# Target-number narrowing moved from the vector engine to GpSimd, and gather pacing relaxed for the early edge groups

A Trainium2 kernel in raw Bass, reviewed for correctness before it was run.

## The reference

~~~python
import numpy as np
import jax
import jax.numpy as jnp
def _softmax(x, axis=-1):
    return jax.nn.softmax(x, axis=axis)
def _gelu(x):
    return jax.nn.gelu(x, approximate=True)
def _silu(x):
    return jax.nn.silu(x)
def _sigmoid(x):
    return jax.nn.sigmoid(x)
def _layernorm(x, axis=-1, eps=1e-05):
    m = jnp.mean(x, axis=axis, keepdims=True)
    v = jnp.var(x, axis=axis, keepdims=True)
    return (x - m) / jnp.sqrt(v + eps)
def _scatter_add(tgt, idx, src, axis=0):
    return tgt.at[idx].add(src)
def _segment_sum(src, seg, n):
    return jax.ops.segment_sum(src, seg, n)
kernel_name = 'mk_gps_d1_gnn_r32_48c606'
def setup_inputs(seed: int=0):
    np.random.seed(seed)
    _w = jnp.asarray
    def _rec_inputs():
        import jax
        import jax.numpy as jnp
        _gk = jax.random.key(seed)
        x = -0.0003713 + 1 * jax.random.normal(jax.random.fold_in(_gk, 1), (3125, 256), jnp.float32)
        src = jax.random.randint(jax.random.fold_in(_gk, 2), (50000,), 0, 3125, jnp.int32)
        dst = jax.random.randint(jax.random.fold_in(_gk, 3), (50000,), 0, 3125, jnp.int32)
        _o = jnp.argsort(dst, stable=True)
        src = src[_o]
        dst = dst[_o]
        return (x, src, dst)
    x, src, dst = _rec_inputs()
    def _L0_gnn_setup():
        import jax, jax.numpy as jnp
        import numpy as np
        N = 50000
        E = 25000
        F_IN = 256
        K = 8
        F_OUT = 32
        NEG_SLOPE = 0.2
        key = jax.random.key(seed)
        k1, k2, k3, k4, k5, k6 = jax.random.split(key, 6)
        x = jax.random.normal(k1, (N, F_IN), dtype=jnp.float32)
        edge_index = jax.random.randint(k2, (2, E), 0, N, dtype=jnp.int64)
        W = jax.random.normal(k3, (F_IN, K * F_OUT), dtype=jnp.float32) * (2.0 / (F_IN + K * F_OUT)) ** 0.5
        b = jax.random.uniform(k4, (K * F_OUT,), dtype=jnp.float32)
        a_src = jax.random.normal(k5, (1, K, F_OUT), dtype=jnp.float32) * (2.0 / (K * F_OUT + 1)) ** 0.5
        a_trg = jax.random.normal(k6, (1, K, F_OUT), dtype=jnp.float32) * (2.0 / (K * F_OUT + 1)) ** 0.5
        return {'x': x, 'edge_index': edge_index, 'W': W, 'b': b, 'a_src': a_src, 'a_trg': a_trg}
    _L0_gnn_all = _L0_gnn_setup()
    _L0_gnn_in = {k: v for k, v in _L0_gnn_all.items() if k in ('W', 'b', 'a_src', 'a_trg')}
    del _L0_gnn_all
    def _L0_mix_setup():
        import jax, jax.numpy as jnp
        import numpy as np
        C_CURV = 1.0
        MIN_NORM = 1e-15
        BALL_EPS = 1e-05
        ATT_EPS = 1e-15
        DIM = 32
        def _norm(x):
            return jnp.clip(jnp.linalg.norm(x, axis=-1, keepdims=True), MIN_NORM)
        def proj(x, c):
            maxnorm = (1.0 - BALL_EPS) / jnp.sqrt(c)
            n = _norm(x)
            return jnp.where(n > maxnorm, x / n * maxnorm, x)
        def expmap0(u, c):
            sc = jnp.sqrt(c)
            n = _norm(u)
            return jnp.tanh(sc * n) * u / (sc * n)
        def logmap0(p, c):
            sc = jnp.sqrt(c)
            n = _norm(p)
            return jnp.arctanh(jnp.clip(sc * n, -1.0 + 1e-07, 1.0 - 1e-07)) * p / (sc * n)
        def mobius_add(x, y, c):
            x2 = jnp.sum(x * x, -1, keepdims=True)
            y2 = jnp.sum(y * y, -1, keepdims=True)
            xy = jnp.sum(x * y, -1, keepdims=True)
            num = (1 + 2 * c * xy + c * y2) * x + (1 - c * x2) * y
            den = 1 + 2 * c * xy + c * c * x2 * y2
            return num / jnp.clip(den, MIN_NORM)
        def conv1d(x, w, pad, groups=1):
            return jax.lax.conv_general_dilated(x, w, (1,), [(pad, pad)], dimension_numbers=('NCH', 'OIH', 'NCH'), feature_group_count=groups)
        def batchnorm(x, gamma, beta):
            mean = jnp.mean(x, axis=(0, 2), keepdims=True)
            var = jnp.var(x, axis=(0, 2), keepdims=True)
            xn = (x - mean) * jax.lax.rsqrt(var + 1e-05)
            return gamma[None, :, None] * xn + beta[None, :, None]
        def _reference_tuple_inner(x, w_qkv, bn_gamma, bn_beta, w_dw, w_pw, w_res, b_res):
            c = C_CURV
            h = logmap0(proj(x, c), c)
            h = jnp.transpose(h, (1, 2, 0))
            h = conv1d(h, w_qkv, pad=2)
            h = batchnorm(h, bn_gamma, bn_beta)
            h = jax.nn.relu(jnp.transpose(h, (2, 0, 1)))
            qkv = proj(expmap0(h, c), c)
            t = jnp.transpose(logmap0(proj(qkv, c), c), (1, 2, 0))
            s = conv1d(t, w_dw, pad=2, groups=t.shape[1])
            s = conv1d(s, w_pw, pad=0, groups=t.shape[1] // DIM)
            cat = jnp.concatenate([t, s], axis=1)
            ai = proj(expmap0(jnp.transpose(cat, (2, 0, 1)), c), c)
            t2 = logmap0(proj(ai, c), c)
            L, N, C2 = t2.shape
            g = C2 // (3 * DIM)
            qkv3 = jnp.transpose(t2, (1, 2, 0)).reshape(N, g, 3 * DIM, L)
            q, k, v = jnp.split(qkv3, 3, axis=2)
            q = jax.nn.relu(q)
            k = jax.nn.relu(k)
            vk = jnp.einsum('ngdl,ngel->ngde', v, k)
            out = jnp.einsum('ngde,ngdl->ngdl', vk, q)
            out = out / (jnp.sum(v, -1, keepdims=True) + ATT_EPS)
            out = jnp.transpose(out.reshape(N, g * DIM, L), (2, 0, 1))
            fx_h = proj(expmap0(out, c), c)
            ft = jnp.transpose(logmap0(proj(fx_h, c), c), (1, 2, 0))
            ft = conv1d(ft, w_res, pad=0) + b_res[None, :, None]
            fx = proj(expmap0(jnp.transpose(ft, (2, 0, 1)), c), c)
            residual = mobius_add(fx, x, c)
            return (fx, residual)
        key = jax.random.key(seed)
        ks = jax.random.split(key, 6)
        L, N, C, TD = (64, 16, 256, 256)
        x = jax.random.normal(ks[0], (L, N, C), jnp.float32) * 0.05
        w_qkv = jax.random.normal(ks[1], (3 * TD, C, 5), jnp.float32) / np.sqrt(C * 5)
        bn_gamma = jnp.ones((3 * TD,), jnp.float32)
        bn_beta = jnp.zeros((3 * TD,), jnp.float32)
        w_dw = jax.random.normal(ks[2], (3 * TD, 1, 5), jnp.float32) / np.sqrt(5.0)
        w_pw = jax.random.normal(ks[3], (3 * TD, DIM, 1), jnp.float32) / np.sqrt(DIM)
        w_res = jax.random.normal(ks[4], (C, 2 * TD, 1), jnp.float32) / np.sqrt(2 * TD)
        b_res = jnp.zeros((C,), jnp.float32)
        return {'x': x, 'w_qkv': w_qkv, 'bn_gamma': bn_gamma, 'bn_beta': bn_beta, 'w_dw': w_dw, 'w_pw': w_pw, 'w_res': w_res, 'b_res': b_res}
    _L0_mix_all = _L0_mix_setup()
    _L0_mix_in = {k: v for k, v in _L0_mix_all.items() if k in ('w_qkv', 'bn_gamma', 'bn_beta', 'w_dw', 'w_pw', 'w_res', 'b_res')}
    del _L0_mix_all
    def _L0_ffn_setup():
        import jax, jax.numpy as jnp
        import numpy as np
        BN_EPS = 0.001
        def _bn(h, g, b, m, v):
            return g * (h - m) * jax.lax.rsqrt(v + BN_EPS) + b
        key = jax.random.key(seed)
        ks = jax.random.split(key, 8)
        B, F, Df = (256, 64, 256)
        E, H, D = (8, 256, 256)
        s1 = 1.0 / np.sqrt(Df)
        s2 = 1.0 / np.sqrt(H)
        return {'x': jax.random.normal(ks[0], (B, F, Df), jnp.float32), 'Wr': jax.random.normal(ks[1], (Df, E), jnp.float32) * s1, 'br': jnp.zeros((E,), jnp.float32), 'W1': jax.random.normal(ks[2], (E, Df, H), jnp.float32) * s1, 'b1': jnp.zeros((E, H), jnp.float32), 'g1': jnp.ones((E, H), jnp.float32), 'be1': jnp.zeros((E, H), jnp.float32), 'm1': jnp.zeros((E, H), jnp.float32), 'v1': jnp.ones((E, H), jnp.float32), 'W2': jax.random.normal(ks[3], (E, H, H), jnp.float32) * s2, 'b2': jnp.zeros((E, H), jnp.float32), 'g2': jnp.ones((E, H), jnp.float32), 'be2': jnp.zeros((E, H), jnp.float32), 'm2': jnp.zeros((E, H), jnp.float32), 'v2': jnp.ones((E, H), jnp.float32), 'Wo': jax.random.normal(ks[4], (E, H, D), jnp.float32) * s2, 'bo': jnp.zeros((E, D), jnp.float32)}
    _L0_ffn_all = _L0_ffn_setup()
    _L0_ffn_in = {k: v for k, v in _L0_ffn_all.items() if k in ('Wr', 'br', 'W1', 'b1', 'g1', 'be1', 'm1', 'v1', 'W2', 'b2', 'g2', 'be2', 'm2', 'v2', 'Wo', 'bo')}
    del _L0_ffn_all
    return {'x': x, 'src': src, 'dst': dst, 'L0_gnn_W': _L0_gnn_in['W'], 'L0_gnn_b': _L0_gnn_in['b'], 'L0_gnn_a_src': _L0_gnn_in['a_src'], 'L0_gnn_a_trg': _L0_gnn_in['a_trg'], 'L0_mix_w_qkv': _L0_mix_in['w_qkv'], 'L0_mix_bn_gamma': _L0_mix_in['bn_gamma'], 'L0_mix_bn_beta': _L0_mix_in['bn_beta'], 'L0_mix_w_dw': _L0_mix_in['w_dw'], 'L0_mix_w_pw': _L0_mix_in['w_pw'], 'L0_mix_w_res': _L0_mix_in['w_res'], 'L0_mix_b_res': _L0_mix_in['b_res'], 'L0_ffn_Wr': _L0_ffn_in['Wr'], 'L0_ffn_br': _L0_ffn_in['br'], 'L0_ffn_W1': _L0_ffn_in['W1'], 'L0_ffn_b1': _L0_ffn_in['b1'], 'L0_ffn_g1': _L0_ffn_in['g1'], 'L0_ffn_be1': _L0_ffn_in['be1'], 'L0_ffn_m1': _L0_ffn_in['m1'], 'L0_ffn_v1': _L0_ffn_in['v1'], 'L0_ffn_W2': _L0_ffn_in['W2'], 'L0_ffn_b2': _L0_ffn_in['b2'], 'L0_ffn_g2': _L0_ffn_in['g2'], 'L0_ffn_be2': _L0_ffn_in['be2'], 'L0_ffn_m2': _L0_ffn_in['m2'], 'L0_ffn_v2': _L0_ffn_in['v2'], 'L0_ffn_Wo': _L0_ffn_in['Wo'], 'L0_ffn_bo': _L0_ffn_in['bo']}
def reference(x, src, dst, L0_gnn_W, L0_gnn_b, L0_gnn_a_src, L0_gnn_a_trg, L0_mix_w_qkv, L0_mix_bn_gamma, L0_mix_bn_beta, L0_mix_w_dw, L0_mix_w_pw, L0_mix_w_res, L0_mix_b_res, L0_ffn_Wr, L0_ffn_br, L0_ffn_W1, L0_ffn_b1, L0_ffn_g1, L0_ffn_be1, L0_ffn_m1, L0_ffn_v1, L0_ffn_W2, L0_ffn_b2, L0_ffn_g2, L0_ffn_be2, L0_ffn_m2, L0_ffn_v2, L0_ffn_Wo, L0_ffn_bo):
    import jax
    import jax.numpy as jnp
    def _L0_gnn_ref(x, edge_index, W, b, a_src, a_trg):
        import jax, jax.numpy as jnp
        import numpy as np
        N = 50000
        E = 25000
        F_IN = 256
        K = 8
        F_OUT = 32
        NEG_SLOPE = 0.2
        n = x.shape[0]
        loops = jnp.arange(n, dtype=edge_index.dtype)
        src = jnp.concatenate([edge_index[0], loops])
        trg = jnp.concatenate([edge_index[1], loops])
        h_prime = (x @ W + b).reshape(n, K, F_OUT)
        h_src = jnp.sum(h_prime * a_src, axis=2)
        h_trg = jnp.sum(h_prime * a_trg, axis=2)
        e = h_src[src] + h_trg[trg]
        e = jax.nn.leaky_relu(e, negative_slope=NEG_SLOPE)
        e = e - jnp.max(e)
        exp_e = jnp.exp(e)
        denom = jax.ops.segment_sum(exp_e, trg, num_segments=n)
        alpha = exp_e / (denom[trg] + 1e-10)
        msg = h_prime[src] * alpha[:, :, None]
        out = jax.ops.segment_sum(msg, trg, num_segments=n)
        return out.reshape(n, K * F_OUT)
    def _L0_mix_ref(x, w_qkv, bn_gamma, bn_beta, w_dw, w_pw, w_res, b_res):
        import jax, jax.numpy as jnp
        import numpy as np
        C_CURV = 1.0
        MIN_NORM = 1e-15
        BALL_EPS = 1e-05
        ATT_EPS = 1e-15
        DIM = 32
        def _norm(x):
            return jnp.clip(jnp.linalg.norm(x, axis=-1, keepdims=True), MIN_NORM)
        def proj(x, c):
            maxnorm = (1.0 - BALL_EPS) / jnp.sqrt(c)
            n = _norm(x)
            return jnp.where(n > maxnorm, x / n * maxnorm, x)
        def expmap0(u, c):
            sc = jnp.sqrt(c)
            n = _norm(u)
            return jnp.tanh(sc * n) * u / (sc * n)
        def logmap0(p, c):
            sc = jnp.sqrt(c)
            n = _norm(p)
            return jnp.arctanh(jnp.clip(sc * n, -1.0 + 1e-07, 1.0 - 1e-07)) * p / (sc * n)
        def mobius_add(x, y, c):
            x2 = jnp.sum(x * x, -1, keepdims=True)
            y2 = jnp.sum(y * y, -1, keepdims=True)
            xy = jnp.sum(x * y, -1, keepdims=True)
            num = (1 + 2 * c * xy + c * y2) * x + (1 - c * x2) * y
            den = 1 + 2 * c * xy + c * c * x2 * y2
            return num / jnp.clip(den, MIN_NORM)
        def conv1d(x, w, pad, groups=1):
            return jax.lax.conv_general_dilated(x, w, (1,), [(pad, pad)], dimension_numbers=('NCH', 'OIH', 'NCH'), feature_group_count=groups)
        def batchnorm(x, gamma, beta):
            mean = jnp.mean(x, axis=(0, 2), keepdims=True)
            var = jnp.var(x, axis=(0, 2), keepdims=True)
            xn = (x - mean) * jax.lax.rsqrt(var + 1e-05)
            return gamma[None, :, None] * xn + beta[None, :, None]
        def _reference_tuple_inner(x, w_qkv, bn_gamma, bn_beta, w_dw, w_pw, w_res, b_res):
            c = C_CURV
            h = logmap0(proj(x, c), c)
            h = jnp.transpose(h, (1, 2, 0))
            h = conv1d(h, w_qkv, pad=2)
            h = batchnorm(h, bn_gamma, bn_beta)
            h = jax.nn.relu(jnp.transpose(h, (2, 0, 1)))
            qkv = proj(expmap0(h, c), c)
            t = jnp.transpose(logmap0(proj(qkv, c), c), (1, 2, 0))
            s = conv1d(t, w_dw, pad=2, groups=t.shape[1])
            s = conv1d(s, w_pw, pad=0, groups=t.shape[1] // DIM)
            cat = jnp.concatenate([t, s], axis=1)
            ai = proj(expmap0(jnp.transpose(cat, (2, 0, 1)), c), c)
            t2 = logmap0(proj(ai, c), c)
            L, N, C2 = t2.shape
            g = C2 // (3 * DIM)
            qkv3 = jnp.transpose(t2, (1, 2, 0)).reshape(N, g, 3 * DIM, L)
            q, k, v = jnp.split(qkv3, 3, axis=2)
            q = jax.nn.relu(q)
            k = jax.nn.relu(k)
            vk = jnp.einsum('ngdl,ngel->ngde', v, k)
            out = jnp.einsum('ngde,ngdl->ngdl', vk, q)
            out = out / (jnp.sum(v, -1, keepdims=True) + ATT_EPS)
            out = jnp.transpose(out.reshape(N, g * DIM, L), (2, 0, 1))
            fx_h = proj(expmap0(out, c), c)
            ft = jnp.transpose(logmap0(proj(fx_h, c), c), (1, 2, 0))
            ft = conv1d(ft, w_res, pad=0) + b_res[None, :, None]
            fx = proj(expmap0(jnp.transpose(ft, (2, 0, 1)), c), c)
            residual = mobius_add(fx, x, c)
            return (fx, residual)
        return _reference_tuple_inner(x, w_qkv, bn_gamma, bn_beta, w_dw, w_pw, w_res, b_res)[0]
    def _L0_ffn_ref(x, Wr, br, W1, b1, g1, be1, m1, v1, W2, b2, g2, be2, m2, v2, Wo, bo):
        import jax, jax.numpy as jnp
        import numpy as np
        BN_EPS = 0.001
        def _bn(h, g, b, m, v):
            return g * (h - m) * jax.lax.rsqrt(v + BN_EPS) + b
        feat = jnp.mean(x, axis=0)
        w = jax.nn.softmax(feat @ Wr + br, axis=-1)
        h = jnp.einsum('bfd,edh->bfeh', x, W1) + b1
        h = jax.nn.relu(_bn(h, g1, be1, m1, v1))
        h = jnp.einsum('bfeh,ehk->bfek', h, W2) + b2
        h = jax.nn.relu(_bn(h, g2, be2, m2, v2))
        y = jnp.einsum('bfeh,ehd->bfed', h, Wo) + bo
        return jnp.einsum('bfed,fe->bfd', y, w)
    edge_index = jnp.stack([src, dst])
    xn = _layernorm(x, axis=-1)
    x = x + _L0_gnn_ref(xn, edge_index, L0_gnn_W, L0_gnn_b, L0_gnn_a_src, L0_gnn_a_trg) + _L0_mix_ref(xn[None], L0_mix_w_qkv, L0_mix_bn_gamma, L0_mix_bn_beta, L0_mix_w_dw, L0_mix_w_pw, L0_mix_w_res, L0_mix_b_res)[0]
    x = x + _L0_ffn_ref(_layernorm(x, axis=-1)[None], L0_ffn_Wr, L0_ffn_br, L0_ffn_W1, L0_ffn_b1, L0_ffn_g1, L0_ffn_be1, L0_ffn_m1, L0_ffn_v1, L0_ffn_W2, L0_ffn_b2, L0_ffn_g2, L0_ffn_be2, L0_ffn_m2, L0_ffn_v2, L0_ffn_Wo, L0_ffn_bo)[0]
    return x
_drawn_inputs = setup_inputs
def setup_inputs(seed=0):
    import zlib
    import numpy as np
    out = dict(_drawn_inputs(seed))
    spreads = {'L0_mix_bn_gamma': (1.0, 0.6),
     'L0_mix_bn_beta': (0.0, 0.562),
     'L0_mix_b_res': (0.0, 0.43),
     'L0_ffn_br': (0.0, 0.1),
     'L0_ffn_b1': (0.0, 0.381),
     'L0_ffn_g1': (1.0, 0.2),
     'L0_ffn_be1': (0.0, 0.376),
     'L0_ffn_m1': (0.0, 0.364),
     'L0_ffn_v1': (1.0, 0.6),
     'L0_ffn_b2': (0.0, 0.27),
     'L0_ffn_g2': (1.0, 0.2),
     'L0_ffn_be2': (0.0, 0.28),
     'L0_ffn_m2': (0.0, 0.28),
     'L0_ffn_v2': (1.0, 0.6),
     'L0_ffn_bo': (0.0, 0.1)}
    factors = {'L0_mix_w_dw': 8.0, 'L0_mix_w_pw': 8.0}
    for name, (base, spread) in spreads.items():
        noise = np.random.default_rng([zlib.crc32(name.encode()), seed]).standard_normal(out[name].shape)
        drawn = base * np.exp(spread * noise) if base else spread * noise
        out[name] = jnp.asarray(drawn.astype(out[name].dtype))
    for name, factor in factors.items():
        out[name] = (out[name] * factor).astype(out[name].dtype)
    return out
~~~

## The kernel before

This version passed the check below.

Parts that the change does not touch are left out, as marked.

~~~python
import itertools
import math
from contextlib import ExitStack
import numpy as np
import concourse.bass as bass
from concourse import mybir
F32 = mybir.dt.float32
F32R = mybir.dt.float32r
BF16 = mybir.dt.bfloat16
I32 = mybir.dt.int32
I16 = mybir.dt.int16
ALU = mybir.AluOpType
ACT = mybir.ActivationFunctionType
AX = mybir.AxisListType
P = 128
N = 3125
E = 50000
F = 256
KC = F // P
H = 8
DH = F // H
NT = -(-N // P)
LASTN = N - (NT - 1) * P
EVEN_ROWS = LASTN // 16 * 16
NPAD = NT * P
HW = F + 2 * H
ROW = F + H
XP = F + 2
C2 = 768
MC = C2 // P
OC = 512
NX = 8
LN_EPS, BN_EPS, FBN_EPS, ATT_EPS, GAT_EPS = 1e-5, 1e-5, 1e-3, 1e-15, 1e-10
MIN_NORM = 1e-15
MAXNORM = float(np.float32(1.0 - 1e-5))
ATANH_MAX = math.atanh(MAXNORM)
SLOPE = 0.2
EC = 12
EG = EC * P
NG = -(-E // EG)
LASTE = E - (NG - 1) * EG
REST, PART = divmod(LASTE, P)
CHUNKS = [EC] * (NG - 1) + [-(-LASTE // P)]
TSHIFT = P.bit_length() - 1
PAD_DST = -1000000
SLOTS = 5
ROUNDS = 3 * -(-NT // 2)
EXPS = ROW
ROWC = 384
XT = 8
MIX0 = 2
CUT = 18
LEAD = 2
AHEAD = 8
ROW_PARTS = [(0, 8), (8, 16), (16, NT)]
TURNED = 8
LEADING = 2
STATS_AT = {3: 1, 10: 2}
ROOTS_AT = {5: 1, 12: 2}
TARGETS_IN = 20
PARTS = 3
XS = 4
BLOCKS = 7
BLOCK_TILES = [NT // BLOCKS + (i < NT % BLOCKS) for i in range(BLOCKS)]
FIRST_TILE = [sum(BLOCK_TILES[:b]) for b in range(BLOCKS)]
STEPS = [(e, i) for i in range(BLOCKS) for e in range(2)] + [(e, i) for e in range(2, NX) for i in range(BLOCKS)]
RAMP = 2 * BLOCKS
SHARE = RAMP + 1
FIRST_STEP = {e: STEPS.index((e, 0)) for e in range(NX)}
LAST_STEP = {e: STEPS.index((e, BLOCKS - 1)) for e in range(NX)}
SPLIT = {FIRST_STEP[e] - 2 + m: (e, m) for e in range(2, NX) for m in range(3)}
HALVES = [[(t, min(2, FIRST_TILE[b] + BLOCK_TILES[b] - t)) for t in range(FIRST_TILE[b], FIRST_TILE[b] + BLOCK_TILES[b], 2)]
          for b in range(BLOCKS)]
NA = 16
QUADS = [[[t for t in (start + q, start + 4 + q) if t < NT] for q in range(2)]
         for octet in range(0, NT, 8) for start in (octet, octet + 2) if start < NT]
QUADS = [[tiles for tiles in quad if tiles] for quad in QUADS]
SHARE_SUMS, SHARE_TILES = [0], [0]
# ... lines 79 to 81 left out
WIDE = SHARE + len(QUADS) + 1
PIECES = HALVES[0] + list(zip(FIRST_TILE[1:], BLOCK_TILES[1:]))
STRIP = 32
STRIPS = P // STRIP
TURNS = -(-NT // STRIPS)
MAXB = 512
# ... lines 88 to 93 left out
PIECES_TO = [0]
# ... lines 95 to 108 left out
def program(nc, a, out):
    with ExitStack() as ctx:
        def sb(name, shape, dt=F32):
            return ctx.enter_context(nc.sbuf_tensor(name, shape, dt))
        def sem(name):
            return ctx.enter_context(nc.semaphore(name))
        table = nc.dram_tensor("projected_rows", [NPAD, ROW], F32, kind="Internal").ap()
        dst16 = nc.dram_tensor("targets16", [NG * EG], I16, kind="Internal").ap()
        bank = [ctx.enter_context(nc.psum_tensor(f"bank{i}", [P, 512], F32)) for i in range(8)]
        b_q, b_k, b_v, b_o, b_z, b_hte = bank[:6]
        b_seg = bank[6:8]
        with ExitStack() as late:
            def late_sb(name, columns_, dt=F32R):
                return late.enter_context(nc.sbuf_tensor(name, [P, columns_], dt))
# ... lines 123 to 131 left out
            ew_all = late_sb("ew", 2 * 2 * 3 * KC * F)
            late_sb("under_slots", (SLOTS + 1) * EC * ROW - 2 * KC * NPAD - 2 * 2 * 3 * KC * F, F32)
            hid_all = [late_sb(f"hid{i}", KC * MAXB, F32) for i in range(2)]
            hil_all = [late_sb(f"hil{i}", KC * MAXB) for i in range(4)]
            late_sb("under_x", 2 * KC * MAXB, F32)
            odd_ = [late_sb(f"odd{i}", KC * MAXB) for i in range(2)]
        FRH, FRL = (b[:, :].rearrange("p (k n) -> p k n", k=KC) for b in (frh_all, frl_all))
# ... lines 139 to 145 left out
        with ExitStack() as early_stack:
            def early_sb(name, columns_, dt=F32):
                return early_stack.enter_context(nc.sbuf_tensor(name, [P, columns_], dt))
# ... lines 149 to 153 left out
        FM = sb("feat_rows", [P, KC, NPAD])
        mixed = FM[:, :, :].rearrange("p c (t n) -> p t c n", n=P)
        ACC = sb("sums", [P, NT + 1, ROW])
        G = [sb(f"G{i}", [P, EC, ROW]) for i in range(SLOTS)]
# ... lines 158 to 161 left out
        U = sb("U", [P, 2, 3, OC])
# ... lines 163 to 166 left out
        TT = [b[:, 0:2 * MC * P].rearrange("p (c n) -> p c n", c=MC) for b in (tt_all, tt_odd)]
# ... lines 168 to 231 left out
        early = uflat.bitcast(I32)
        dst_rows = early[0:NG, 0:EG]
        dst_l = early[:, EG:EG + NG * EC].rearrange("p (g c) -> p g c", c=EC)
        mod_l = early[:, EG + NG * EC:EG + 2 * NG * EC].rearrange("p (g c) -> p g c", c=EC)
# ... lines 236 to 239 left out
        xst = [uflat[:, i * XS * F:(i + 1) * XS * F].rearrange("p (t f) -> p t f", f=F) for i in range(2)]
        d16 = ohT[1][:, :].bitcast(I16)[0:NG, 0:EG]
        ohf = [oh[i][:, :, :].rearrange("p c w -> p (c w)") for i in range(2)]
        wx = ohf[0][:, 0:KC * HW].rearrange("p (k n) -> p k n", k=KC)
# ... lines 244 to 248 left out
        S = ohf[1][:, 0:2 * XP].rearrange("p (k n) -> p k n", k=KC)
# ... lines 250 to 259 left out
        for names_ in (
            "x_pad x_last xt_pad wa_in w_in b_in w_mix w_ffn edge_fill edges idn ablk_zero consts",
            "vchain achain gchain rsq_in rsq_out",
            "wt_ready wt_mm wa_ready wa_mm wx_ready hst_done rng_ready rng_mm dst_in d16_ready d16_out",
            "rows_in xs_ready sym_tr tr_done fs_ready proj_mm hp_ready tout",
            "cm_in cm_tr cm_red cm_mm exs_in exs_out k_mm shifted cov_mm s_copied",
# ... lines 266 to 277 left out
        xt_part = [sem(f"xt_part{i}") for i in range(len(ROW_PARTS))]
        gath = [sem(f"gath{i}") for i in range(SLOTS)]
        dstl = [sem(f"dstl{i}") for i in range(2)]
        dstf = [sem(f"dstf{i}") for i in range(2)]
# ... lines 282 to 285 left out
        def rounds_of(t):
# ... lines 287 to 289 left out
            both = ((first_,), (first_ + 1,)) if t % 2 == 0 else ((first_ + 2,), ())
            return tuple(tuple(r for r in slot if r < ROUNDS) for slot in both)
        def round_of(r):
            pair, part = divmod(r, 3)
# ... lines 294 to 309 left out
        def _(sp):
# ... lines 311 to 321 left out
            whole = (NG - 1) * EG
            sp.dma_start(dst_rows[0:NG - 1, :], a["dst"][0:whole].rearrange("(g e) -> g e", e=EG)).then_inc(s["dst_in"], 16)
            sp.dma_start(dst_rows[NG - 1:NG, 0:LASTE], a["dst"][whole:E][None, :]).then_inc(s["dst_in"], 16)
            sp.dma_start(dst_rows[NG - 1:NG, LASTE:EG], a["dst"][whole:whole + EG - LASTE][None, :]).then_inc(s["dst_in"], 16)
            for buf, lay, flat in ((src_l, "src_l", "src"), (dst_l, "dst_l", "dst")):
                sp.dma_start(buf[:, 0:NG - 1, :], a[lay]).then_inc(s["edges"], 16)
# ... lines 328 to 343 left out
            for t in range(NT):
                if t == TARGETS_IN - 4:
                    sp.wait_ge(s["d16_ready"], 1)
                    sp.dma_start(dst16.rearrange("(g e) -> g e", e=EG), d16).then_inc(s["d16_out"], 16)
                sp.wait_ge(s["hp_ready"], t + 1)
                sp.dma_start(table[t * P:(t + 1) * P, :], ACC[:, t, :]).then_inc(s["tout"], 16)
# ... lines 350 to 354 left out
                for m, w in enumerate(("W1", "W2", "Wo")):
                    src = a[w][e:e + 1].rearrange("e (k p) f -> p (e k) f", p=P)
                    sp.dma_start(raw[e % 2][:, m], src).then_inc(w_raw[e % 2], 16)
            def rows_back(b):
                first_ = FIRST_TILE[b]
                whole_ = min(BLOCK_TILES[b], NT - 1 - first_)
                src = a["x"][first_ * P:(first_ + whole_) * P, :].rearrange("(t p) f -> p t f", p=P)
                sp.dma_start(xst[b % 2][:, 0:whole_, :], src).then_inc(x_back[b % 2], 16)
                if whole_ < BLOCK_TILES[b]:
                    sp.dma_start(xst[b % 2][0:LASTN, whole_, :], a["x"][(NT - 1) * P:N, :]).then_inc(x_back[b % 2], 16)
            for g in range(2, NG):
                if g == NT + MIX0 + 4:
                    sp.wait_ge(s["o_tr"], NT)
                    sp.wait_ge(s["no2_ready"], NT)
                    rows_back(0)
                    rows_back(1)
                targets(g)
                if g == NT + MIX0 + 4:
                    sp.wait_ge(s["u_mm"], 3 * NT)
                    sp.wait_ge(s["z_mm"], ROUNDS)
                    weights(0)
                    weights(1)
            sp.wait_ge(s["bo_clear"], 1)
            for q in range(STRIPS):
                for part in range(3):
                    row = q * STRIP + part * NX
                    sp.dma_start(bo_raw[row:row + NX, :], a["bo"]).then_inc(s["bo_in"], 16)
            for b in range(2, BLOCKS):
                sp.wait_ge(s["rows_added"], b - 1)
                rows_back(b)
            for e in range(2, NX):
                sp.wait_ge(s["w_hi"], 3 * (e - 1))
                sp.wait_ge(s["w_lo"], 3 * (e - 1))
                weights(e)
            full = (NX - 1) * BLOCKS
            for b in range(BLOCKS - 1):
                sp.wait_ge(s["y_add"], PIECES_TO[full + b + 1])
                for t in tiles_of(b):
                    store(sp, t, 0, P, "out_done")
            t = NT - 1
            sp.wait_ge(s["y_tile"], 1)
            store(sp, t - 2, 0, P, "out_done")
            sp.wait_ge(s["y_tile"], 3)
            store(sp, t, 0, EVEN_ROWS, "out_done")
            sp.wait_ge(s["out_done"], 16 * (NT - 1))
            sp.wait_ge(s["out_act"], 32)
        @block.gpsimd
        def _(pool):
            g = nc.gpsimd
            chain = Chain(pool, s["gchain"])
            g.memset(x_in[:, NT - 1, 0:F], 0.0).then_inc(s["x_pad"], 1)
            g.memset(FM[:, :, N:NPAD], 0.0).then_inc(s["xt_pad"], 1)
            g.memset(ablk[:, :, :], 0.0).then_inc(s["ablk_zero"], 1)
            g.memset(ones[:, :], 1.0).then_inc(s["consts"], 1)
            chain.link(g.memset(ident[:, :], 0.0))
            g.affine_select(out=ident[:, :], in_=ident[:, :], compare_op=ALU.not_equal, fill=1.0, base=0,
                            pattern=[[-1, P]], channel_multiplier=1).then_inc(s["idn"], 1)
            g.memset(src_l[:, NG - 1, :], 0).then_inc(s["edge_fill"], 1)
            g.memset(dst_l[:, NG - 1, :], PAD_DST).then_inc(s["edge_fill"], 1)
            g.memset(ip[:, 1:MC + 1, :], 0.0).then_inc(s["consts"], 1)
            g.iota(row_i, pattern=[[1, P]], base=0, channel_multiplier=0).then_inc(s["consts"], 1)
            g.iota(col_i[:, :], pattern=[[0, 1]], base=0, channel_multiplier=1).then_inc(s["consts"], 1)
            g.memset(avg[:, :], 1.0 / P).then_inc(s["consts"], 1)
            g.memset(x_in[:, :, F:XP], 1.0).then_inc(s["consts"], 1)
            def gather(grp):
                slot, t, paced = grp % SLOTS, grp - LEAD - MIX0, grp >= SLOTS
                need(pool, s["g_free"], grp - SLOTS + 1)
                if paced:
                    need(pool, s["msg_ready"], grp - LEAD)
                elif grp == 3:
                    pool.wait_ge(s["cov_mm"], 1)
                for c in range(CHUNKS[grp]):
                    if paced and c == 5:
                        need(pool, s["hte_ready"], grp - LEAD + 2)
                    if paced and c == 9 and t < NT:
                        pool.wait_ge(s["u_mm"], 3 * t + 3)
                    g.indirect_dma_start(
                        out=G[slot][:, c, :], out_offset=None, in_=table[:, :],
                        in_offset=bass.IndirectOffsetOnAxis(ap=src_l[:, grp, c:c + 1], axis=0),
                    ).then_inc(gath[slot], 16)
            pool.wait_ge(s["edges"], 16 * 6)
            pool.wait_ge(s["tout"], 16 * NT)
            for grp in range(NG):
                gather(grp)
            pool.wait_ge(s["r_mm"], NT)
            g.memset(bo_raw, 0.0).then_inc(s["bo_clear"], 1)
        @block.scalar
        def _(act):
            A = nc.scalar
            chain = Chain(act, s["achain"])
            for dst, src in ((acol[:, :], a["acol"]), (bcol[:, :], a["bcol"])):
                act.dma_start(dst, src).then_inc(s["wa_in"], 16)
            act.dma_start(hbias[:, 0:F], a["b"][None, :].broadcast_to([P, F])).then_inc(s["b_in"], 16)
            act.preload_act_table_set("natural_log_exp_and_others")
            act.wait_ge(s["ablk_zero"], 1)
            act.wait_ge(s["wa_in"], 32)
            per_chunk = P // DH
            for c in range(KC):
                for q in range(per_chunk):
                    h = c * per_chunk + q
                    rows = slice(q * DH, (q + 1) * DH)
                    ins = A.copy(ablk[rows, c, h:h + H + 1:H], acol[rows, c:c + 3:2])
            ins.then_inc(s["wa_ready"], 1)
            act.wait_ge(s["wt_mm"], 1)
            A.copy(wx[:, :, 0:F], b_hte[:, :].rearrange("p (k f) -> p k f", k=KC)).then_inc(s["wx_ready"], 1)
            act.wait_ge(s["wa_mm"], 1)
            A.copy(wx[:, :, F:HW], b_z[:, 0:KC * 2 * H].rearrange("p (k h) -> p k h", k=KC)).then_inc(s["wx_ready"], 1)
            A.copy(hbias[:, F:HW], b_z[:, 64:64 + 2 * H]).then_inc(s["wx_ready"], 1)
            def turned(t):
                act.wait_ge(s["tr_done"], t + 1)
                A.copy(FM[:, :, t * P:(t + 1) * P], turn_bank(t)[:, 0:F].rearrange("p (k n) -> p k n", k=KC)).then_inc(s["fs_ready"], 1)
            def targets_part(t):
                act.wait_ge(s["hp_ready"], t + 1)
                A.activation(hst[:, t, :], project_bank(t)[:, F:HW], ACT.Identity, scale=nd["rstd"][:, t:t + 1]).then_inc(s["hst_done"], 1)
            def inverse_root(y, v, count, tiles=slice(0, NT)):
                act.wait_ge(s["rsq_in"], count)
                chain.link(A.activation(nd["fsq"][:, tiles], v[:, tiles], ACT.Ln))
                A.activation(y[:, tiles], nd["fsq"][:, tiles], ACT.Exp, scale=-0.5).then_inc(s["rsq_out"], 1)
            def norm1(t):
                A.activation(x_in[:, t, 0:F], x_in[:, t, 0:F], ACT.Identity, bias=nd["nb"][:, t:t + 1], scale=nd["scale"][:, t:t + 1]).then_inc(s["xs_ready"], 1)
            inverse_root(nd["rstd"], nd["t1"], 1, slice(*ROW_PARTS[0]))
            for t in range(NT):
                targets_part(t)
                if t in STATS_AT:
                    inverse_root(nd["rstd"], nd["t1"], STATS_AT[t] + 1, slice(*ROW_PARTS[STATS_AT[t]]))
            inverse_root(nd["n"], nd["n2"], 4)
            act.wait_ge(s["rsq_in"], 5)
            A.activation(nd["t1"], nd["t0"], ACT.Ln).then_inc(s["rsq_out"], 1)
            act.wait_ge(s["rows_in"], 1)
            for t in range(LEADING):
                norm1(t)
            for t in range(NT):
                if t + LEADING < NT:
                    norm1(t + LEADING)
                turned(t)
            act.wait_ge(s["exs_in"], 1)
            A.activation(b_z[:, 0:NT * H].rearrange("p (t h) -> p t h", h=H), exr[:, :, :], ACT.Exp, bias=negc[:, 0:1]).then_inc(s["exs_out"], 1)
            act.wait_ge(s["cov_mm"], 1)
            A.copy(S[:, 0, 0:F + 1], bank[0][:, 0:F + 1]).then_inc(s["s_copied"], 1)
            act.wait_ge(s["sym_tr"], 1)
            A.copy(S[:, 1, 0:F + 1], bank[1][:, 0:F + 1]).then_inc(s["s_copied"], 1)
            def exponentials(g):
                ch, par = CHUNKS[g], g % 2
                act.wait_ge(s["zl_ready"], g + 1)
                A.activation(G[g % SLOTS][:, 0:ch, F:ROW], zed[par][:, 0:ch, :], ACT.Exp, bias=negc[:, 0:1])
                if g >= 2:
                    act.wait_ge(s["acc_done"], g - 1)
# ... lines 502 to 560 left out
            for g in range(NG):
                t = g - MIX0
                if 0 <= t - 1 < NT:
                    out_features(t - 1)
# ... lines 565 to 575 left out
                for r in late_rounds:
                    batch_norm(r)
                if g == NA + MIX0 + 1:
                    act.wait_ge(s["rsq_in"], 7)
                    scale_in(slice(0, NA))
                if NA + MIX0 + 2 <= g < NA + MIX0 + 2 + NA // 2:
                    for i in range(2):
                        norms(2 * (g - NA - MIX0 - 2) + i)
                if g == NT + MIX0:
                    act.wait_ge(s["rsq_in"], 8)
                    scale_in(slice(NA, NT))
                if g == NT + MIX0 + 1:
                    act.wait_ge(s["faff_in"], 1)
                    chain.link(A.activation(ftmp[:, :, :], fvec[:, 4:10:5, :], ACT.Ln))
# ... lines 590 to 595 left out
                    A.activation(nd["ff"], nd["t1"], ACT.Exp, scale=-0.5).then_inc(s["rsq_out"], 1)
                if g == NT + MIX0 + 2:
                    act.wait_ge(s["th_in"], 2)
                    A.activation(nd["t1"], nd["n"], ACT.Tanh).then_inc(s["th_out"], 1)
                    act.preload_act_table_set("natural_log_exp_and_others")
                    act.wait_ge(s["ff_ready"], 1)
                    for tt in range(FIRST_TILE[2]):
                        scaled(tt)
                if g == NT + MIX0 + 3:
                    for tt in range(FIRST_TILE[2], NT):
                        scaled(tt)
# ... lines 607 to 661 left out
            for n in range(total):
                b, odd = divmod(n, 2)
                if not odd and 0 < b < BLOCKS - 1:
                    rstd(b + 2)
                    norm2(b + 2)
# ... lines 667 to 672 left out
                if n == 0:
                    softmax(0)
                if not odd and 1 < b < BLOCKS - 1:
                    features_of(b + 1)
                if odd and b + 1 < BLOCKS:
                    softmax(b + 1)
                hidden(n, 1)
# ... lines 680 to 695 left out
        def _(pe):
            T = nc.tensor
# ... lines 698 to 784 left out
            def sums_of(g):
                ch = CHUNKS[g]
                for c in range(ch):
                    ins = T.matmul(b_seg[g % 2][:, 0:ROW], oh[g % 2][:, c, :], G[g % SLOTS][:, c, :], start=(c == 0), stop=(c == ch - 1))
                return ins
            later = {}
# ... lines 791 to 854 left out
            for g in range(1, NG):
                t = g - MIX0
                if g + 1 < NG:
                    targets(g + 1)
# ... lines 859 to 992 left out
            for n in range(total):
                b, odd = divmod(n, 2)
                if n + 1 < total:
                    first(n + 1)
                if odd and b + 1 < BLOCKS:
                    scores(b + 1)
                if n == 0:
                    turns_of(1)
                second(n)
                if not odd and 0 < b < BLOCKS - 1:
                    turns_of(b + 1)
                if n >= 1:
# ... lines 1005 to 1011 left out
        def _(dve):
            V = nc.vector
# ... lines 1014 to 1047 left out
                    ins = row_stats(t)
                link(ins)
                mean_and_variance(slice(lo, hi))
                V.tensor_scalar(nd["t1"][:, lo:hi], mv[:, lo:hi, 1], LN_EPS, None, ALU.add).then_inc(s["rsq_in"], 1)
            def part_roots(i):
                tiles = slice(*ROW_PARTS[i])
                dve.wait_ge(s["rsq_out"], i + 1)
                newton(nd["rstd"][:, tiles], nd["t1"][:, tiles], nd["t0"][:, tiles])
            var = mv[:, :, 1]
            def row_norms():
                link(V.tensor_tensor(nd["t0"], nd["rstd"], nd["rstd"], ALU.mult))
                link(V.tensor_tensor(nd["t0"], nd["t0"], var, ALU.mult))
                link(V.tensor_scalar(nd["n2"], nd["t0"], float(F), MIN_NORM ** 2, ALU.mult, ALU.max))
                V.tensor_copy(nd["t2"], nd["n2"]).then_inc(s["rsq_in"], 1)
            def ball_ratio():
                dve.wait_ge(s["rsq_out"], 4)
                newton(nd["n"], nd["n2"], nd["t0"])
                link(V.tensor_tensor(nd["t0"], nd["n2"], nd["n"], ALU.mult))
                link(V.tensor_scalar(nd["t0"], nd["t0"], MAXNORM, None, ALU.min))
                link(V.tensor_scalar(nd["t1"], nd["t0"], -1.0, 1.0, ALU.mult, ALU.add))
                link(V.tensor_scalar(nd["t0"], nd["t0"], 1.0, None, ALU.add))
                link(V.reciprocal(nd["scale"], nd["t1"]))
                V.tensor_tensor(nd["t0"], nd["t0"], nd["scale"], ALU.mult).then_inc(s["rsq_in"], 1)
            def small_norms():
                x2, series = nd["no2"], nd["rs"]
                link(V.tensor_scalar(x2, nd["n2"], 0.01, None, ALU.min))
                link(V.tensor_scalar(series, x2, 1.0 / 9, 1.0 / 7, ALU.mult, ALU.add))
                for c in (1.0 / 5, 1.0 / 3, 1.0):
                    link(V.tensor_tensor(series, series, x2, ALU.mult))
                    link(V.tensor_scalar(series, series, c, None, ALU.add))
                link(V.tensor_scalar(nd["nf2"], nd["n2"], 0.01, None, ALU.is_lt))
            def row_scales():
                f0, t1, series = nd["f0"], nd["t1"], nd["rs"]
                dve.wait_ge(s["rsq_out"], 5)
                link(V.scalar_tensor_tensor(out=f0, in0=t1, scalar=0.5, in1=nd["n"], op0=ALU.mult, op1=ALU.mult))
                link(V.tensor_tensor(series, series, f0, ALU.subtract))
                link(V.tensor_tensor(series, series, nd["nf2"], ALU.mult))
                link(V.tensor_tensor(f0, f0, series, ALU.add))
                link(V.tensor_tensor(nd["scale"], nd["rstd"], f0, ALU.mult))
                V.scalar_tensor_tensor(out=nd["nb"], in0=mv[:, :, 0], scalar=-1.0, in1=nd["scale"], op0=ALU.mult, op1=ALU.mult).then_inc(s["rows_in"], 1)
            def project(t):
                dve.wait_ge(s["proj_mm"], t + 1)
                V.scalar_tensor_tensor(out=ACC[:, t, :], in0=project_bank(t)[:, 0:ROW], scalar=nd["rstd"][:, t:t + 1],
                                       in1=hbias[:, 0:ROW], op0=ALU.mult, op1=ALU.add).then_inc(s["hp_ready"], 1)
            def largest():
                link(V.tensor_reduce(rng_i[:, 4:5], dst_rows, AX.X, ALU.max))
            def smallest():
                link(V.tensor_reduce(rng_i[:, 2:3], dst_rows, AX.X, ALU.min))
                V.tensor_scalar(rng_i[:, 3:4], rng_i[:, 2:3], P - 1, None, ALU.bitwise_and)
                V.tensor_scalar(rng_i[:, 0:1], rng_i[:, 2:3], TSHIFT, None, ALU.arith_shift_right)
                link(V.tensor_tensor(rng_i[:, 5:6], rng_i[:, 4:5], rng_i[:, 2:3], ALU.subtract))
                link(V.tensor_scalar(rng_i[:, 1:2], rng_i[:, 5:6], TSHIFT, None, ALU.arith_shift_right))
                link(V.tensor_copy(rng_f, rng_i[:, 0:4]))
                V.tensor_tensor(rng_d.rearrange("p (c g) -> p c g", c=4), ident[0:NG, 0:NG][:, None, :].broadcast_to([NG, 4, NG]),
                                rng_f[:, :, None].broadcast_to([NG, 4, NG]), ALU.mult).then_inc(s["rng_ready"], 1)
            part_stats(0)
            part_roots(0)
            dve.wait_ge(s["wx_ready"], 3)
            dve.wait_ge(s["b_in"], 16)
            for t in range(NT):
                project(t)
                if t in STATS_AT:
                    part_stats(STATS_AT[t])
                if t in ROOTS_AT:
                    part_roots(ROOTS_AT[t])
                if t == 13:
                    dve.wait_ge(s["dst_in"], 48)
                    V.tensor_copy(d16, dst_rows).then_inc(s["d16_ready"], 1)
            row_norms()
            dve.wait_ge(s["hst_done"], NT)
            heads = hst[:, 0:NT, :]
            link(V.tensor_tensor(heads, heads, hbias[:, F:HW][:, None, :].broadcast_to([P, NT, 2 * H]), ALU.add))
            V.tensor_reduce(mx2[:, 0:1], hst[:, 0:NT, 0:H], AX.XY, ALU.max)
            link(V.tensor_reduce(mx2[:, 2:3], hst[:, 0:NT, H:2 * H], AX.XY, ALU.max))
            V.tensor_scalar(mx2[:, 1:2], mx2[:, 2:3], 0.0, None, ALU.max).then_inc(s["cm_in"], 1)
            link(V.memset(hst[:, NT, :], 0.0))
            link(V.tensor_tensor(exr[:, :, :], hst[:, 0:NT, 0:H], hst[:, 0:NT, H:2 * H], ALU.add))
            link(V.scalar_tensor_tensor(out=exr[:, :, :], in0=exr[:, :, :], scalar=SLOPE, in1=exr[:, :, :], op0=ALU.mult, op1=ALU.max))
            ball_ratio()
            small_norms()
            row_scales()
            largest()
            smallest()
            dve.wait_ge(s["cm_tr"], 1)
            V.tensor_reduce(mxr[:, :], b_hte[0:2, 0:P], AX.X, ALU.max).then_inc(s["cm_red"], 1)
            dve.wait_ge(s["cm_mm"], 1)
            link(V.tensor_scalar(tiny[:, 0:1], b_hte[:, 256:257], SLOPE, None, ALU.mult))
            link(V.tensor_tensor(tiny[:, 1:2], tiny[:, 0:1], b_hte[:, 256:257], ALU.max))
            V.tensor_scalar(negc[:, :], tiny[:, 1:2], -1.0, None, ALU.mult).then_inc(s["exs_in"], 1)
            dve.wait_ge(s["k_mm"], 1)
            def shift(tiles):
                for t in tiles:
                    dve.wait_ge(s["tr_done"], t + 1)
                    V.tensor_tensor(x_in[:, t, 0:F], x_in[:, t, 0:F], b_o[:, 0:F], ALU.subtract).then_inc(s["shifted"], 1)
            shift(range(4))
            V.tensor_copy(dk[:, :, 1], b_o[:, F:F + KC])
            V.tensor_copy(col_f[:, :], col_i[:, :])
            link(V.tensor_scalar(low_i[:, :], col_i[:, :], 3 * NX, None, ALU.bitwise_and))
            link(V.tensor_scalar(low[:, :], low_i[:, :], 2 * NX, None, ALU.is_equal))
            V.tensor_scalar(keep[:, :], low[:, :], -2.0, 1.0, ALU.mult, ALU.add)
            V.tensor_copy(row_f, row_i)
            dve.wait_ge(s["edges"], 16 * 6)
            V.tensor_copy(dst_f[:, :, :], dst_l)
            link(V.tensor_scalar(mod_l, dst_l, P - 1, None, ALU.bitwise_and))
            V.tensor_copy(mod_f[:, :, :], mod_l)
            dve.wait_ge(s["rng_mm"], 1)
            V.tensor_copy(tab[:, :, :].rearrange("a g c -> a c g"), b_v[0:1, 0:2 * NG].rearrange("a (c g) -> a c g", c=2))
            V.tensor_copy(firstm[:, :], b_v[:, 3 * NG:4 * NG])
            link(V.tensor_copy(first_f[:, :], b_v[:, 2 * NG:3 * NG]))
            link(V.tensor_scalar(below[:, :], firstm[:, :], col_f[:, 0:1], None, ALU.is_gt))
            V.tensor_scalar(above[:, :], below[:, :], -1.0, 1.0, ALU.mult, ALU.add)
            link(V.tensor_tensor(target[:, :], first_f[:, :], firstm[:, :], ALU.subtract))
            link(V.tensor_scalar(target[:, :], target[:, :], col_f[:, 0:1], None, ALU.add))
            link(V.scalar_tensor_tensor(out=target[:, :], in0=below[:, :], scalar=float(P), in1=target[:, :], op0=ALU.mult, op1=ALU.add))
            hht = hst[:, :, H:2 * H]
            link(V.tensor_copy(hst3[:, :, 0, :], hht))
            link(V.tensor_tensor(hrem[:, :, :], hht, hst3[:, :, 0, :], ALU.subtract))
            link(V.tensor_copy(hst3[:, :, 1, :], hrem[:, :, :]))
            link(V.tensor_tensor(hrem[:, :, :], hrem[:, :, :], hst3[:, :, 1, :], ALU.subtract))
            link(V.tensor_copy(hst3[:, :, 2, :], hrem[:, :, :]))
            turns_a = dve.alloc_register("dve_extra_a")
            turns_b = dve.alloc_register("dve_extra_b")
            dve.reg_mov(turns_a, 0)
            dve.reg_mov(turns_b, 0)
            tile_of, more_of = {}, {}
            def load_window(g):
                _, values = nc.values_load_multi_w_load_instructions(tab[0:1, g, :], engines=[mybir.EngineType.DVE], min_val=0, max_val=NT - 1,
                                                                          skip_runtime_bounds_check_because="targets are node numbers")
                tile_of[g], more_of[g] = values
            def drained(ins):
                dve.drain()
            def halves(tile):
                return [hst3[:, bass.ds(tile + i, 1), :, :].rearrange("p a j h -> p (a j h)") for i in range(2)]
# ... lines 1181 to 1194 left out
            def scores(g):
                ch, par = CHUNKS[g], g % 2
                z = zed[par][:, 0:ch, :]
                dve.wait_ge(gath[g % SLOTS], sum(16 * CHUNKS[i] for i in range(g % SLOTS, g + 1, SLOTS)))
                dve.wait_ge(s["hte_ready"], g + 1)
                V.tensor_reduce(z, parts_of(ch), AX.X, ALU.add).then_inc(s["z_part"], 1)
                dve.wait_ge(s["z_part"], g + 1)
                V.tensor_tensor(z, z, G[g % SLOTS][:, 0:ch, F:ROW], ALU.add).then_inc(s["z_done"], 1)
                more = more_of[g]
                with dve.If(more > 0):
# ... lines 1205 to 1231 left out
            def targets_of(g):
                ch, par = CHUNKS[g], g % 2
                dve.wait_ge(s["exp_done"], g + 1 if g <= NT + MIX0 else g)
                onehot(oh[par][:, 0:ch, :], key[:, g, 0:ch], par, ch)
            def largest_weights(g):
# ... lines 1237 to 1241 left out
            def messages(g):
                ch, par = CHUNKS[g], g % 2
                if g < NG - 1:
                    largest_weights(g)
                m3 = G[g % SLOTS][:, 0:ch, 0:F].rearrange("p c (h d) -> p c h d", h=H)
                V.tensor_tensor(m3, m3, exps(par, ch)[:, :, :, None].broadcast_to([P, ch, H, DH]), ALU.mult).then_inc(s["msg_ready"], 1)
            def accumulate(g, tile):
# ... lines 1249 to 1374 left out
            for g in range(1, NG):
                t = g - MIX0
                if g == NT + MIX0 + 1:
                    scale_in(slice(NA, NT))
                if g == NT + MIX0 + 2:
                    dve.wait_ge(s["nf2_ready"], NT)
                    V.tensor_scalar(nd["t0"], nd["nf2"], MIN_NORM ** 2, None, ALU.max).then_inc(s["th_in"], 1)
# ... lines 1382 to 1400 left out
                if 0 <= t < NT:
                    ratio(t)
                if g == NT + MIX0 + 3:
                    add_rows(0)
                if t >= NT and g + 1 < NG:
                    scores(g + 1)
                if g == NA + MIX0 + 1:
                    scale_in(slice(0, NA))
                if g == NA + MIX0 + 2:
                    dve.wait_ge(s["rsq_out"], 7)
                    scale_out(slice(0, NA))
                if NA + MIX0 + 2 <= g < NA + MIX0 + 2 + NA // 2:
                    for i in range(2):
                        with_bias(2 * (g - NA - MIX0 - 2) + i)
                if g == NT + MIX0 + 1:
                    dve.wait_ge(s["w_ffn"], 48)
                    v_ = fvec[:, 4:10:5, :]
# ... lines 1418 to 1431 left out
                    V.tensor_tensor(wrl[:, :, :], wr[:, :, :], wrh[:, :, :].bitcast(F32), ALU.subtract).then_inc(s["wr_lo"], 1)
                if g == NT + MIX0 + 2:
                    dve.wait_ge(s["rsq_out"], 9)
                    newton(nd["ff"], nd["t0"], nd["t1"])
# ... lines 1436 to 1560 left out
            for n in range(total):
                b, odd = divmod(n, 2)
                if odd and b + 1 < BLOCKS:
                    softmax_in(b + 1)
                if n + 1 < total:
                    rest_of(n + 1, 0)
                if n == 0:
                    softmax_out(0)
                if odd and b + 2 < BLOCKS:
                    statistics(b + 3)
                if n < 2:
                    split_weights(1, n + 1)
                if n in SPLIT:
                    split_weights(*SPLIT[n])
                if not odd and 0 < b < BLOCKS - 1:
                    rest_rows_of(b + 1)
                if odd and b + 1 < BLOCKS:
                    softmax_out(b + 1)
                if odd and b + 2 < BLOCKS:
                    rstd(b + 3)
                rest_of(n, 1)
                if n >= 1:
                    add_outputs(n - 1)
                if not odd and b + 2 < BLOCKS:
                    add_rows(b + 2)
                    node_rows(b + 3)
# ... lines 1587 to 1619 left out
def kernel(**inputs):
# ... lines 1621 to 1624 left out
    args = {k: nc.dram_tensor(f"in_{k}", v.shape, mybir.dt.from_np(v.dtype), kind="ExternalInput").ap() for k, v in arrays.items()}
    out = nc.dram_tensor("out", (N, F), F32, kind="ExternalOutput").ap()
# ... lines 1627 to 1630 left out
~~~

## The change

The int32 to int16 copy of the edge targets leaves the vector engine's projection loop and runs on GpSimd, which is idle there until the table is written. The sync engine still waits on `d16_ready` before it sends `d16` to DRAM. Edge groups 5 to 9 are no longer held at chunks 5 and 9 by `hte_ready` and `u_mm`, so the gather pipeline fills sooner. From group 10 on, the pacing is as before.

~~~diff
--- before.py
+++ after.py
@@ -416,23 +416,25 @@
             g.iota(col_i[:, :], pattern=[[0, 1]], base=0, channel_multiplier=1).then_inc(s["consts"], 1)
             g.memset(avg[:, :], 1.0 / P).then_inc(s["consts"], 1)
             g.memset(x_in[:, :, F:XP], 1.0).then_inc(s["consts"], 1)
             def gather(grp):
-                slot, t, paced = grp % SLOTS, grp - LEAD - MIX0, grp >= SLOTS
+                slot, t, paced, settled = grp % SLOTS, grp - LEAD - MIX0, grp >= SLOTS, grp >= 2 * SLOTS
                 need(pool, s["g_free"], grp - SLOTS + 1)
                 if paced:
                     need(pool, s["msg_ready"], grp - LEAD)
                 elif grp == 3:
                     pool.wait_ge(s["cov_mm"], 1)
                 for c in range(CHUNKS[grp]):
-                    if paced and c == 5:
+                    if settled and c == 5:
                         need(pool, s["hte_ready"], grp - LEAD + 2)
-                    if paced and c == 9 and t < NT:
+                    if settled and c == 9 and t < NT:
                         pool.wait_ge(s["u_mm"], 3 * t + 3)
                     g.indirect_dma_start(
                         out=G[slot][:, c, :], out_offset=None, in_=table[:, :],
                         in_offset=bass.IndirectOffsetOnAxis(ap=src_l[:, grp, c:c + 1], axis=0),
                     ).then_inc(gath[slot], 16)
+            pool.wait_ge(s["dst_in"], 48)
+            g.tensor_copy(d16, dst_rows).then_inc(s["d16_ready"], 1)
             pool.wait_ge(s["edges"], 16 * 6)
             pool.wait_ge(s["tout"], 16 * NT)
             for grp in range(NG):
                 gather(grp)
@@ -1109,11 +1111,8 @@
                 if t in STATS_AT:
                     part_stats(STATS_AT[t])
                 if t in ROOTS_AT:
                     part_roots(ROOTS_AT[t])
-                if t == 13:
-                    dve.wait_ge(s["dst_in"], 48)
-                    V.tensor_copy(d16, dst_rows).then_inc(s["d16_ready"], 1)
             row_norms()
             dve.wait_ge(s["hst_done"], NT)
             heads = hst[:, 0:NT, :]
             link(V.tensor_tensor(heads, heads, hbias[:, F:HW][:, None, :].broadcast_to([P, NT, 2 * H]), ALU.add))
~~~

## The check

The check is the build for the chip, then a run in the instruction-level simulator with its race detector on. The run must end, and the outputs must be finite and agree with the reference within bounds. The ways it can end:

A. it passes
B. a data race: two accesses to the same memory (SBUF, PSUM or DRAM) that nothing orders, a PSUM bank conflict among them
C. a semaphore race: a wait that different increments can meet, or an increment or clear that is not ordered with a wait and can change what the wait sees
D. deadlock or hang: instructions wait on each other for ever, whether the build finds the cycle, the simulator stops, or the run times out
E. NaN or inf turns up in an output or on the way
F. wrong values: finite, but they differ from the reference by more than the check allows
G. a read of memory that was never written or still holds another tile's data, or an access out of bounds
H. the build refuses the kernel: no space, an operand or instruction that the hardware rules do not allow, or a check of the builder such as low-precision accumulation
I. the chip stops the program with an error

## The review, before the run

**1. `dst_rows` (least trusted).** Three sync-queue DMAs write it, each adding 16 to `dst_in`, 48 in all. It now has two reading engines:
- GpSimd's `g.tensor_copy(d16, dst_rows)`, guarded by `pool.wait_ge(s["dst_in"], 48)`.
- The vector engine's `largest()` and `smallest()`, which reduce `dst_rows` for the target range.

Neither reduction has a wait of its own. Before the change they were covered by `dve.wait_ge(s["dst_in"], 48)` at `t == 13`, earlier in the same stream. The change deletes that wait together with the copy.

An indirect path could still order them, so each vector wait ahead of `largest()` needs tracing:
- `hst_done` and `rsq_out` come from ScalarE. ScalarE has waited only on `hp_ready`, `rsq_in`, the `wa_*`/`wt_mm` setup and GpSimd's `ablk_zero`. That last increment precedes GpSimd's new wait.
- `proj_mm` comes from TensorE, whose inputs are the x tiles and `wx`. Its body is partly hidden, but nothing there should need targets before `rng_ready`.
- `wx_ready` and `b_in` do not involve `dst_in`.
- GpSimd's knowledge of `dst_in` leaves through `d16_ready` to the sync engine at tile 16, then, on one path, through `tout` back to GpSimd, then through the gathers. The vector engine first sees `gath` in `scores`, long after `largest()`.
- `dve.wait_ge(s["edges"], 16 * 6)` comes after both reductions and counts other DMAs.

A wait on an x load that the same sync queue issues before the target loads would not help. The Trainium skill's page "DMA: Bandwidth & Descriptors" says completion is not FIFO per issuing engine. In simulated time the three loads surely land long before 25 projections finish, so the values would be right. The DMA write and the vector read are nevertheless unordered, which is what a race detector reports. A `dst_in` wait hidden in the omitted helper lines before `part_stats` would close this, but beside the deleted one it would have been redundant.

**2. `d16` in `ohT[1]`.** The write now happens as soon as the targets land, not after projection 13. An early alias of `ohT[1]` in the omitted lines could collide. The visible early views `wx` and `S` lie in `oh`, not `ohT`. The DRAM copy is ordered by `sp.wait_ge(s["d16_ready"], 1)`, with one increment and one wait. Later writers of `ohT[1]` depend on target loads that follow that copy.

**3. GpSimd's read of `dst_rows` against later writes to `U`.** Safe. The sync engine passes `d16_ready` before the last table stores, GpSimd waits `tout` at `16 * NT`, and the vector engine waits `gath` before the mix work.

**4. Gather slots.** Groups 5 to 9 reuse slots 0 to 4. Each waits `g_free >= grp - 4`, that is 1 to 5, and `msg_ready >= grp - 2`, that is 3 to 7. Chunks 0 to 4 already relied on those two waits alone, and chunks 5 to 11 have the same consumers. First use over early buffers happens in groups 0 to 4, including the `cov_mm` wait at group 3, and is unchanged. `gath[slot]` still gains 12 × 16 per full group, and the next group on a slot starts only after that slot is freed.

**5. Deadlock.** GpSimd's preceding work waits only on its own chain, and `dst_in` comes from DMAs that the sync engine issues before it waits on anything but GpSimd's earlier `x_pad` and `edge_fill` increments. `d16_ready` therefore arrives before tile 16 can stall, and `tout` still reaches its count. Removing pacing waits adds no cycle.

**6. Types and values.** `d16` and `dst_rows` are both 33 partitions by 1536 elements. Targets lie in 0 to 3124, which fits int16 and is exact through fp32. The tail of the last row is filled from real targets, so nothing is unwritten. Both operands are in SBUF, so GpSimd may access them.

Chances: A 0.17, B 0.73, C 0.02, D 0.02, E 0.01, F 0.01, G 0.02, H 0.01, I 0.01.

Forecast: B.

## The result

The version failed with a data race.

~~~text
RaceCondition: Single-core race (core 0)
READ(U) without proper synchronization with prior op WRITE(U) that updates dst_in to 16, but this READ only waited on dst_in >= 0. The prior op is SDMA packets on HWDGE queue of SP (qSPDynamicHW) engines 0,1,2,3,4,5,6,7,8,9,10,11,12,13,14,15 (#8 on engine 0).
Prior Instruction I-62 :  SP DMACopy wait:S[edge_fill]>=2 out=[dt.int32@U_set:[[3072, 32], [1, 1536]]] in=[dt.int32@in_dst_set:[[1536, 32], [1, 1536]]] queue=qSPDynamicHW mode=Copy oob_is_err=True cce_op=AluOpType.bypass single_packet=False ant_dge_precooked=True  update:S[dst_in]+=16
Current Instruction I-11395 : DVE TensorReduce out=[dt.int32@rng_i_set+4:[[6, 33], [1, 1]]] in=[dt.int32@U_set:[[3072, 33], [1, 1536]]] op=AluOpType.max axis=AxisListType.X  update:S[vchain]++1
~~~

## The repair

A later version passed the same check. Against the failing version:

~~~diff
--- before.py
+++ after.py
@@ -1086,18 +1086,19 @@
                 link(V.tensor_tensor(series, series, nd["nf2"], ALU.mult))
                 link(V.tensor_tensor(f0, f0, series, ALU.add))
                 link(V.tensor_tensor(nd["scale"], nd["rstd"], f0, ALU.mult))
                 V.scalar_tensor_tensor(out=nd["nb"], in0=mv[:, :, 0], scalar=-1.0, in1=nd["scale"], op0=ALU.mult, op1=ALU.mult).then_inc(s["rows_in"], 1)
             def project(t):
                 dve.wait_ge(s["proj_mm"], t + 1)
                 V.scalar_tensor_tensor(out=ACC[:, t, :], in0=project_bank(t)[:, 0:ROW], scalar=nd["rstd"][:, t:t + 1],
                                        in1=hbias[:, 0:ROW], op0=ALU.mult, op1=ALU.add).then_inc(s["hp_ready"], 1)
             def largest():
+                dve.wait_ge(s["dst_in"], 48)
                 link(V.tensor_reduce(rng_i[:, 4:5], dst_rows, AX.X, ALU.max))
             def smallest():
                 link(V.tensor_reduce(rng_i[:, 2:3], dst_rows, AX.X, ALU.min))
                 V.tensor_scalar(rng_i[:, 3:4], rng_i[:, 2:3], P - 1, None, ALU.bitwise_and)
                 V.tensor_scalar(rng_i[:, 0:1], rng_i[:, 2:3], TSHIFT, None, ALU.arith_shift_right)
                 link(V.tensor_tensor(rng_i[:, 5:6], rng_i[:, 4:5], rng_i[:, 2:3], ALU.subtract))
                 link(V.tensor_scalar(rng_i[:, 1:2], rng_i[:, 5:6], TSHIFT, None, ALU.arith_shift_right))
                 link(V.tensor_copy(rng_f, rng_i[:, 0:4]))
                 V.tensor_tensor(rng_d.rearrange("p (c g) -> p c g", c=4), ident[0:NG, 0:NG][:, None, :].broadcast_to([NG, 4, NG]),
~~~

## Why

**The fault.** `dst_rows` is an int32 view of `U`: `early = uflat.bitcast(I32)`, then `dst_rows = early[0:NG, 0:EG]`. With `E = 50000` and `EG = 1536`, `NG` is 33. The sync engine fills it with three DMAs, each ending in `.then_inc(s["dst_in"], 16)`, so only a count of 48 says that all three have landed.

On the vector engine two functions read `dst_rows` to find the target range, `largest()` and `smallest()`. Neither had a wait on `dst_in` of its own. They relied on a line earlier in the same stream, in the projection loop at `t == 13`:

`dve.wait_ge(s["dst_in"], 48)`

That line stood directly above `V.tensor_copy(d16, dst_rows)` and looked like part of the copy. The change moved the copy to GpSimd, gave GpSimd its own `pool.wait_ge(s["dst_in"], 48)`, and deleted the vector engine's wait. GpSimd's wait directly holds back GpSimd's own stream and no other. What GpSimd learns passes through `d16_ready` to the sync engine, which waits for it before later table stores. Nothing the vector engine waits for ahead of `largest()` carries it back.

**The message.** The prior instruction is the first target load: its output covers 32 rows of 1536 int32 in `U`, which is `dst_rows[0:NG - 1, :]`, and it takes `dst_in` to 16. The current one is a vector `TensorReduce` with `op=AluOpType.max` over 33 rows of 1536, written to `rng_i_set+4`. That is `V.tensor_reduce(rng_i[:, 4:5], dst_rows, AX.X, ALU.max)` in `largest()`. The text "this READ only waited on dst_in >= 0" says that the detector found no wait on this semaphore ordering the read, which also rules out one in the lines left out ahead of it.

**The repair.** One added line does it: `dve.wait_ge(s["dst_in"], 48)` at the head of `largest()`. The vector engine now holds the reduction until all three DMAs have counted in full. `smallest()` is called straight after `largest()` on the same engine, so the same wait covers it. This is a cure and not a silencing: it is a real wait for the full completion count, placed in front of the first visible vector read that needs it. No increment changes, and a wait consumes nothing, so GpSimd's wait on 48 still holds.

The repair contains no other changed line. The copy stays on GpSimd and the relaxed pacing of groups 5 to 9 stays as it was. Both are in the version that passed, so neither needed undoing under this check.

**Not settled.** The report names one pair. Whether `smallest()` or the other two loads would have been reported in turn is not run. Whether any value came out wrong in the failing version is not shown either.

## On a chip

Nothing on a chip would hold the vector engine back until the targets have landed, so a late load could give a wrong target range and so wrong windows for the edge groups. This rests on the code and on the Trainium skill's page "DMA: Bandwidth & Descriptors", which says that only the full semaphore count means all data has landed. The 25 projections before the read probably leave the loads ample time, so the harm may seldom or never show; not run.

## The review in hindsight

The forecast of B was right, and on the pair the tool named. The deciding step was to list every reader of `dst_rows` after the change, not only the copy that moved, and to note that the reductions "were covered by `dve.wait_ge(s["dst_in"], 48)` at `t == 13`, earlier in the same stream". It then traced the vector engine's other waits to see whether `dst_in` could arrive through another engine, and found no such way ahead of `largest()`.

One flaw: "the three loads surely land long before 25 projections finish, so the values would be right" is a statement about timing that no line of code and no run supports. It did not bear on the letter. The alias of `ohT[1]` left open under point 2 was not a fault under this check, since the repaired version keeps the early write and passes.

## What to carry to other kernels

When an instruction moves to another engine and takes its wait along, list every later read or overwrite on the old engine of any buffer that the wait guarded. A wait covers all that follows it in its own engine's stream, so deleting it can uncover readers far below that have no wait of their own. A wait on the new engine helps the old one only if some semaphore carries it back before that access. Put the wait in front of the first access that needs it on each engine.
